# A change to a kernel

A Trainium2 kernel in raw Bass. Each change is traced through the code before it is run; then its result is given, and at the end why.

## The inputs

From the reference program:

~~~python
kernel_name = 'mk_cond_resid_d2_seqx_r2_135c8f'
~~~

The reference program's inputs, by name, type and shape:

~~~text
x: float32 [64, 128, 2048]
itok_B_0_15: int32 [64]
itok_B_78_3631: int32 [64]
L0_cond_weights: float32 [16, 128, 128]
L1_cond_log_dt: float32 [128]
L1_cond_C: float32 [128, 64, 2]
L1_cond_log_A_real: float32 [128, 64]
L1_cond_A_imag: float32 [128, 64]
L1_cond_D: float32 [128]
~~~

## The kernel

This version passes the check below. Parts that the changes do not touch are left out, as marked.

~~~python
import math
from contextlib import ExitStack
import concourse.bass as bass
from concourse import mybir
F32 = mybir.dt.float32
F16 = mybir.dt.float16
I32 = mybir.dt.int32
U8 = mybir.dt.uint8
ALU = mybir.AluOpType
ACT = mybir.ActivationFunctionType
P = 128
NB, H, T = 64, 128, 2048
NC = 16
# ... lines 14 to 22 stand in the diff
KS = 256.0
ROUND = 1.5 * 2.0 ** 23
TWO_PI_HI = 6.28125
TWO_PI_LO = 2 * math.pi - TWO_PI_HI
LN2_HI = 0.693359375
# ... lines 28 to 35 stand in the diff
LOOPS = (PAIRS - 4 - PEELED + 1) // UN
def ap(t, offset, dims, parts=P, first=0):
    width = 1
    for n in t.shape[1:]:
        width *= n
    return bass.AP(t, offset + first * width, [[width, parts]] + [list(d) for d in dims])
def build(nc, x, cond, length, w_in, log_dt, c_in, log_a, a_im, d_in, out):
    u_dram = nc.dram_tensor("u_scratch", [H, ROWS, NG, Q], F32, kind="Internal")
    k_dram = nc.dram_tensor("k_scratch", [H, 2, KROW], F16, kind="Internal")
    ctx = ExitStack()
    with ctx:
        def sb(name, shape, dt, where=ctx):
            return where.enter_context(nc.sbuf_tensor(name, shape, dt))
# ... lines 49 to 56 stand in the diff
        d_col = sb("d_col", [P, 1], F32)
        ident = sb("ident", [P, P], F32)
        sign = sb("sign", [P, P], F16)
        eyes = sb("eyes", [P, 2, NM], F16)
        lam_v = sb("lam_v", [P, H, 2, 2], F16)
        mask_i = sb("mask_i", [P, Q], I32)
# ... lines 63 to 73 stand in the diff
        u_t = [sb(f"u_t{i}", [P, 2, 2, 2, NG * ROWS], F16, rows) for i in range(3)]
# ... lines 75 to 81 stand in the diff
        turns = waves[:, NS:2 * NS, :]
        wide = [sb(f"wide{i}", [P, NS, H], F32, making) for i in range(4)]
        turns_r = sb("turns_r", [P, NS, H], F32, making)
        ex = [sb(f"ex{i}", [P, 2, H], F32, making) for i in range(3)]
        ex_i = sb("ex_i", [P, 2, H], I32, making)
        nat = [sb(f"nat{i}", [P, 2 * P], F32, making) for i in range(3)]
        logs = sb("logs", [P, 2, H], F32, making)
        exps = sb("exps", [P, 2, H], F32, making)
# ... lines 90 to 99 stand in the diff
        tables.close()
        sb("making_bytes", [P, (2 * NS + 1 + 5 * NS + 2 * NS) * H + 4 * 2 * H + 3 * 2 * P + 4 * H], F32)
        k_lhs = sb("k_lhs", [P, H, 16], F32)
# ... lines 103 to 105 left out
        ai, cr, ci, dec, e_re, omega, cycles, freq = (
            sb(n, [P, H], F32) for n in ("ai", "cr", "ci", "dec", "e_re", "omega", "cycles", "freq"))
        s_re, s_im, k_a, k_b, c_top = (sb(n, [P, H], F32) for n in ("s_re", "s_im", "k_a", "k_b", "c_top"))
        k_zero = sb("k_zero", [P, 1], F32)
        k_head = sb("k_head", [P, 2, P], F16)
        k_body = [sb(f"k_body{k}", [16, 2, HT, 16], F16) for k in range(2)]
        bank = ctx.enter_context(nc.psum_tensor("bank", [P, 8, 512], F32))
        s_in = [sem(f"s_in{i}") for i in range(5)]
        s_const, s_tr, s_dve, s_pool = (sem(n) for n in ("s_const", "s_tr", "s_dve", "s_pool"))
# ... lines 115 to 124 stand in the diff
        s_ut, s_uh, s_ul = (sem(n) for n in ("s_ut", "s_uh", "s_ul"))
        s_gx, s_gs, s_gh, s_g, s_lam, s_gt, s_gte = (
            sem(n) for n in ("s_gx", "s_gs", "s_gh", "s_g", "s_lam", "s_gt", "s_gte"))
        s_st, s_sth, s_stl = (sem(n) for n in ("s_st", "s_sth", "s_stl"))
        s_out, s_y, s_ov = (sem(n) for n in ("s_out", "s_y", "s_ov"))
        block = ctx.enter_context(nc.Block())
        class Chain:
            def __init__(self, eng, s):
                self.eng, self.s, self.n = eng, s, 0
            def __call__(self, ins):
# ... lines 135 to 149 stand in the diff
        def wait(eng, s, value):
# ... lines 151 to 159 stand in the diff
            sp.dma_start(nat[0][:, NM:P], log_a[:, :]).then_inc(s_in[0], 16)
            sp.dma_start(nat[1][:, 0:NM], a_im[:, :]).then_inc(s_in[0], 16)
            sp.dma_start(nat[1][:, NM:P], a_im[:, :]).then_inc(s_in[0], 16)
            sp.dma_start(nat[2][:, 0:P], c_in.rearrange("h n c -> h (n c)")).then_inc(s_in[0], 16)
            sp.dma_start(nat[2][:, P:2 * P], c_in.rearrange("h n c -> h (n c)")).then_inc(s_in[0], 16)
# ... lines 165 to 204 stand in the diff
                sp.dma_start(u_row[c % 6][:, :, :, :].rearrange("p h g q -> p h (g q)"),
                             u_dram.ap()[bass.ds(2 * (UN * i + c), 2), :, :, :].rearrange("h p g q -> p h (g q)"))\
                    .then_inc(s_row[c % 6], 16)
            def load_toeplitz(i, c):
                wait(sp, s_out, 4 * (UN * i + c - 2))
                src = bass.AP(k_dram, (UN * i + c) * (4 * KROW), [[1, P], [KROW, 4], [1, Q]])
# ... lines 211 to 226 stand in the diff
                    load_toeplitz(0, c)
            def slot(i, c):
                if has(i, c + 2):
                    load_toeplitz(i, c + 2)
                if has(i, c + 3):
                    load_u(i, c + 3)
                if has(i, c - 1):
# ... lines 234 to 240 stand in the diff
            do(pool.memset(ident[:, :], 0.0))
            do(pool.affine_select(out=ident[:, :], in_=ident[:, :], compare_op=ALU.not_equal, fill=1.0,
                                  base=0, pattern=[[-1, P]], channel_multiplier=1))
            for n in range(NS):
                do(pool.memset(p2[:, n:n + 1], 2.0 ** n))
            do(pool.memset(quarter_turn[:, :], math.pi / 2))
            do(pool.memset(sign[:, :], 0.0))
            do(pool.memset(eyes[:, :, :], 0.0))
            for lo, fill in ((0, 1.0), (NM, -1.0)):
                part = sign[lo:lo + NM, lo:lo + NM]
                do(pool.affine_select(out=part, in_=part, compare_op=ALU.not_equal, fill=fill,
                                      base=0, pattern=[[-1, NM]], channel_multiplier=1))
                for half in range(2):
                    part = eyes[lo:lo + NM, half, :]
# ... lines 255 to 261 stand in the diff
                wait(pool, s_g, n - 1)
                for dst, ta, tb in ((g_x, a_re, b_re), (g_y, a_imt, b_imt)):
                    for h in range(2):
                        o = (2 * n + h) * 16
                        pool.tensor_tensor(out=ap(dst[r], h * Q, [[16, 16], [1, 16]]),
                                           in0=ap(ta, o, [[1, 16], [0, 16]]),
                                           in1=ap(tb, o, [[0, 16], [1, 16]]), op=MUL).then_inc(s_gx, 1)
                pool.wait_ge(s_gx, 4 * n + 4)
                pool.tensor_tensor(out=g_x[r][:, :, :], in0=g_x[r][:, :, :], in1=g_y[r][:, :, :], op=SUB)\
# ... lines 271 to 278 stand in the diff
                pool.tensor_tensor(out=lam_sb[c % 2][:, :, :, :, :].rearrange("p h a k m -> p (h a) k m"),
                                   in0=ap(eyes, 0, [[0, 4], [NM, 2], [1, NM]]),
                                   in1=ap(lam_v, 8 * n, [[2, 4], [1, 2], [0, NM]]), op=MUL).then_inc(s_lam, 1)
# ... lines 282 to 297 stand in the diff
            pe.wait_ge(s_const, 2)
            pe.wait_ge(s_in[0], 96)
            srcs = [nat[0][:, 0:P], nat[1][:, 0:P],
                    ap(nat[2], 0, [[P, 2], [2, NM]]), ap(nat[2], 1, [[P, 2], [2, NM]])]
# ... lines 302 to 329 stand in the diff
                pe.wait_ge(s_g, n + 1)
                wait(pe, s_gte, 2 * n)
                for h in range(2):
# ... lines 333 to 339 stand in the diff
                q, g, n = k // NG, k % NG, UN * i + c
                if k == 0:
                    pe.wait_ge(s_row[c % 6], 16 * (i + c // 6 + 1))
                if g == 0:
                    wait(pe, s_ul, 4 * n + q - 1)
                h, tb = q // 2, q % 2
                last = pe.transpose(bank[:, 4 + q % 2, g * P:(g + 1) * P],
                                    u_row[c % 6][:, h, g, tb * P:(tb + 1) * P], ident[:, :])
                if g == NG - 1:
                    last.then_inc(s_ut, 1)
            SPLIT = ((0, 0), (1, 0), (0, 1))
            def inputs_to_state(i, c):
                n = UN * i + c
                pe.wait_ge(s_gte, 2 * n + 2)
                pe.wait_ge(s_ul, 4 * n + 4)
                wait(pe, s_stl, 7 * n)
# ... lines 356 to 363 stand in the diff
                n = UN * i + c
                pe.wait_ge(s_lam, n + 1)
                pe.wait_ge(s_sth, 7 * n + j)
                pe.wait_ge(s_stl, 7 * n + j)
                for h in range(2):
# ... lines 369 to 385 stand in the diff
                        lhs = u[:, h, tb, a, gr * ROWS:(gr + 1) * ROWS]
                        for b in range(2 - a):
# ... lines 388 to 400 stand in the diff
            transpose_g(0, 0)
            for k in range(16):
                transpose_u(0, 0, k)
# ... lines 404 to 428 stand in the diff
            act.dma_start(w_f[:, :, :], w_in.rearrange("s c d -> c s d")).then_inc(s_in[2], 16)
            def waves_of_turns():
# ... lines 431 to 433 left out
                act.wait_ge(s_abs, 1)
                act.activation(turns, turns, ACT.Abs).then_inc(s_abs, 1)
# ... lines 436 to 460 stand in the diff
                n = UN * i + c
                act.wait_ge(s_ut, 4 * n + q + 1)
                if q == 0:
                    wait(act, s_out, 4 * (n - 2))
                act.activation(u_t[c % 3][:, q // 2, q % 2, 0, :], bank[:, 4 + q % 2, :], ACT.Copy, scale=US)\
                    .then_inc(s_uh, 1)
# ... lines 467 to 474 stand in the diff
                    act.wait_ge(s_gt, 2 * n + h + 1)
                    wait(act, s_st, 7 * (n - 1) - 6)
                    act.activation(gt_sb[c % 2][:, h, :, :, :].rearrange("p a b m -> p (a b m)"),
                                   bank[:, 6 + h, :], ACT.Copy).then_inc(s_gte, 1)
            def state_hi(i, c, j):
                n = UN * i + c
                act.wait_ge(s_st, 7 * n + j)
                if j == 1:
                    wait(act, s_out, 4 * (n - 1))
                act.activation(state(st_sb[c % 2], 0, j), new_state(j), ACT.Copy).then_inc(s_sth, 1)
            def out_evac(i, c, v):
                n = UN * i + c
# ... lines 487 to 514 stand in the diff
            do = Chain(dve, s_dve)
            def ts(o, a, s1, s2, op0, op1=None):
                do(dve.tensor_scalar(o, a, s1, s2, op0, op1) if op1 else dve.tensor_scalar(o, a, s1, None, op0))
            def tt(o, a, b, op):
                do(dve.tensor_tensor(out=o, in0=a, in1=b, op=op))
            def stt(o, a, s, b, op0, op1):
                do(dve.scalar_tensor_tensor(out=o, in0=a, scalar=s, in1=b, op0=op0, op1=op1))
            def exponential(o, v, k, r, p, ki):
                ts(r, v, 88.0, -87.0, ALU.min, ALU.max)
                ts(k, r, 1 / math.log(2.0), ROUND, MUL, ADD)
                ts(k, k, ROUND, None, SUB)
                stt(r, k, -LN2_HI, r, MUL, ADD)
                stt(r, k, -LN2_LO, r, MUL, ADD)
                ts(p, r, 1 / 5040, None, MUL)
                for d in (720, 120, 24, 6, 2, 1):
                    stt(p, p, 1 / d, r, ADD, MUL)
                ts(ki, k, 127.0, 2.0 ** 23, ADD, MUL)
                stt(o, p, 1.0, ki.bitcast(F32), ADD, MUL)
            def rsqrt(y, d, t):
                ts(y.bitcast(I32), d.bitcast(I32), -0.5, float(0x5F3759DF), MUL, ADD)
                for _ in range(3):
                    tt(t, y, y, MUL)
# ... lines 537 to 550 stand in the diff
            do(dve.tensor_copy(e_re[:, :], exps[:, 1, :]))
            tt(om, ai[:, :], dt, MUL)
            stt(dec[:, :], exps[:, 1, :], -1.0, dt, MUL, MUL)
            ts(cy, om, 1 / (2 * math.pi), ROUND, MUL, ADD)
            ts(cy, cy, ROUND, None, SUB)
            stt(om, cy, -TWO_PI_HI, om, MUL, ADD)
            stt(om, cy, -TWO_PI_LO, om, MUL, ADD)
            ts(f, om, 1 / (2 * math.pi), None, MUL)
            dve.wait_ge(s_const, 12)
            tt(turns, ap(freq, 0, [[0, NS], [1, H]]), ap(p2, 0, [[1, NS], [0, H]]), MUL)
            ts(turns_r[:, :, :], turns, ROUND, ROUND, ADD, SUB)
            do(dve.tensor_tensor(out=turns, in0=turns, in1=turns_r[:, :, :], op=SUB))
            dve.sem_inc(s_turn, 1)
            r, k, p, ki = (w[:, :, :] for w in wide)
            amp = pw_re[:, :, :]
            tt(r, ap(dec, 0, [[0, NS], [1, H]]), ap(p2, 0, [[1, NS], [0, H]]), MUL)
# ... lines 567 to 639 left out
            for lo, sg in ((0, 1.0), (NM, -1.0)):
                part = slice(lo, lo + NM)
# ... lines 642 to 647 left out
            def product(dst, p1, f1, p2_, f2, op, z0, z, hn):
                for h0 in range(0, H, hn):
# ... lines 650 to 654 left out
                    tt(v(dst, z0), v(p1, 0), fac(*f1), MUL)
                    tt(tmp, v(p2_, 0), fac(*f2), MUL)
                    tt(v(dst, z0), v(dst, z0), tmp, op)
            for re, im, s0 in ((b_re, b_imt, 0), (a_re, a_imt, 4)):
                for lv in range(4):
                    z, fr, fi = 1 << lv, (pw_re, (s0 + lv) * H), (pw_im, (s0 + lv) * H)
                    hn = min(H, 256 // z)
                    product(re, re, fr, im, fi, SUB, z, z, hn)
                    product(im, re, fi, im, fr, ADD, z, z, hn)
            product(k_lhs, a_re, (k_a, 0), a_imt, (k_b, 0), ADD, 0, 16, 16)
            for lo, re_at, im_at, sg in ((0, 0, 1, 1.0), (NM, 1, 0, -1.0)):
                part = slice(lo, lo + NM)
                for at, t, s in ((re_at, pw_re, 1.0), (im_at, pw_im, sg)):
                    hi = ap(lam_v, at, [[4, H]], NM, lo)
# ... lines 669 to 694 stand in the diff
                dve.scalar_tensor_tensor(out=t[:, q // 2, q % 2, 1, :], in0=bank[:, 4 + q % 2, :], scalar=US,
                                         in1=t[:, q // 2, q % 2, 0, :], op0=MUL, op1=SUB).then_inc(s_ul, 1)
            def state_lo(i, c, j):
                dve.wait_ge(s_sth, 7 * (UN * i + c) + j)
                dve.tensor_tensor(out=state(st_sb[c % 2], 1, j), in0=new_state(j),
                                  in1=state(st_sb[c % 2], 0, j), op=SUB).then_inc(s_stl, 1)
            def overlay(i, c, v):
                dve.wait_ge(s_y, 4 * (UN * i + c) + v + 1)
                at = 4 * (c % 2) + v
                dve.memset(pad[0:1, at:at + 1], 0.0)
                g2 = slice(2 * (v % 2), 2 * (v % 2) + 2)
                dve.copy_predicated(o_sb[2 * (c % 2) + v // 2][:, g2, :].rearrange("p g (b t) -> p (g b) t", t=P),
# ... lines 707 to 724 stand in the diff
def kernel(**inputs):
    import numpy as _np
# ... lines 727 to 740 left out
~~~

## The check

Each version is built for the chip and then run in the instruction-level simulator with its race detector on. The run must end, and the outputs must be finite and agree with the reference within bounds. A version can fail by a data race, a semaphore race, a deadlock, NaN or inf, wrong values, a read of memory that it has not written, or a refusal by the build. The simulator fills memory that was never written with NaN and refuses most reads of bytes that still belong to an earlier tile.

## Change 1, to the kernel above

~~~diff
--- before.py
+++ after.py
@@ -14,9 +14,9 @@
 NM = 64
 Q = 256
 NJ = T // Q
-BG = 16
-NG = NB // BG
-ROWS = NJ * BG
+JJ = 2
+NG = NJ // JJ
+ROWS = JJ * NB
 HT = H // 2
 NS = 9
 US = 8.0
@@ -28,8 +28,11 @@
 LN2_LO = math.log(2.0) - LN2_HI
 KROW = 3 * P
 MUL, ADD, SUB = ALU.mult, ALU.add, ALU.subtract
-TAPS = 44
+TAPS = 30
+PIECES = 5
 WAVES = 4
+XS = 6
+STAGES = 4
 PAIRS = H // 2
 UN = 6
 PEELED = 3
@@ -49,8 +52,8 @@
         def sem(name):
             return ctx.enter_context(nc.semaphore(name))
         cond_sb = sb("cond_sb", [1, NB], I32)
-        len_i = sb("len_i", [P, NG], I32)
-        len_f = sb("len_f", [P, NG], F32)
+        len_i = sb("len_i", [P, 1], I32)
+        len_f = sb("len_f", [P, NG + 1], F32)
         row_i = sb("row_i", [P, 1], I32)
         row_f = sb("row_f", [P, 1], F32)
         pad = sb("pad", [P, 8], F32)
@@ -63,11 +66,11 @@
         mask = sb("mask", [P, NG, Q], U8)
         a_re, a_imt = (sb(f"alpha_{n}", [P, H, 16], F32) for n in ("re", "im"))
         b_re, b_imt = (sb(f"beta_{n}", [P, H, 16], F32) for n in ("re", "im"))
-        w_f = sb("w_f", [P, NC, H], F32)
         mixing = ExitStack()
-        x_f = [sb(f"x_f{i}", [P, T], F32, mixing) for i in range(4)]
-        stage = [sb(f"stage{i}", [P, NJ, 2, Q], F32, mixing) for i in range(3)]
-        w_buf = [sb(f"w_buf{i}", [P, H], F32, mixing) for i in range(4)]
+        w_f = sb("w_f", [P, NC, H], F32, mixing)
+        x_f = [sb(f"x_f{i}", [P, T], F32, mixing) for i in range(XS)]
+        stage = [sb(f"stage{i}", [P, JJ, NG, Q], F32, mixing) for i in range(STAGES)]
+        w_buf = [sb(f"w_buf{i}", [P, H], F32, mixing) for i in range(XS)]
         mixing.close()
         rows = ExitStack()
         u_row = [sb(f"u_row{i}", [P, 2, NG, Q], F32, rows) for i in range(6)]
@@ -75,7 +78,7 @@
         o_sb = [sb(f"o_sb{i}", [P, NG, Q], F32, rows) for i in range(4)]
         rows.close()
         top = ExitStack()
-        sb("mixing_bytes", [P, max(4 * T + 3 * NJ * 2 * Q + 4 * H,
+        sb("mixing_bytes", [P, max((XS + STAGES) * T + (XS + NC) * H,
                                    6 * 2 * NG * Q + 3 * 4 * NG * ROWS + 4 * NG * Q)], F32)
         making = ExitStack()
         waves = sb("waves", [P, 2 * NS + 1, H], F32, making)
@@ -90,10 +93,10 @@
         pw_re, pw_im = (sb(f"pw_{n}", [P, NS, H], F32, making) for n in ("re", "im"))
         making.close()
         tables = ExitStack()
-        st_sb = [sb(f"st_sb{i}", [P, 2, 2, NG, NJ, BG], F16, tables) for i in range(2)]
+        st_sb = [sb(f"st_sb{i}", [P, 2, 2, NG * ROWS], F16, tables) for i in range(2)]
         g_x = [sb(f"g_x{i}", [P, 2, Q], F32, tables) for i in range(2)]
         g_y = [sb(f"g_y{i}", [P, 2, Q], F32, tables) for i in range(2)]
-        g_sb = [sb(f"g_sb{i}", [P, 2, 2, Q], F16, tables) for i in range(3)]
+        g_sb = [sb(f"g_sb{i}", [P, 2, 2, Q], F16, tables) for i in range(6)]
         gt_sb = [sb(f"gt_sb{i}", [P, 2, 2, 2, P], F16, tables) for i in range(2)]
         lam_sb = [sb(f"lam_sb{i}", [P, 2, 2, 2, NM], F16, tables) for i in range(2)]
         toep = [sb(f"toep{i}", [P, 2, 2, Q], F16, tables) for i in range(3)]
@@ -115,10 +118,10 @@
         s_turn, s_wave, s_abs, s_wi = (sem(n) for n in ("s_turn", "s_wave", "s_abs", "s_wi"))
         s_tab, s_msk, s_zero = (sem(n) for n in ("s_tab", "s_msk", "s_zero"))
         s_km, s_kh, s_kl, s_kd = (sem(n) for n in ("s_km", "s_kh", "s_kl", "s_kd"))
-        s_x = [sem(f"s_x{i}") for i in range(4)]
-        s_w = [sem(f"s_w{i}") for i in range(4)]
+        s_x = [sem(f"s_x{i}") for i in range(XS)]
+        s_w = [sem(f"s_w{i}") for i in range(XS)]
         s_mm, s_ev = sem("s_mm"), sem("s_ev")
-        s_us = [sem(f"s_us{i}") for i in range(3)]
+        s_us = [sem(f"s_us{i}") for i in range(STAGES)]
         s_row = [sem(f"s_row{i}") for i in range(6)]
         s_store = [sem(f"s_store{i}") for i in range(4)]
         s_t = [sem(f"s_t{i}") for i in range(3)]
@@ -135,15 +138,13 @@
                 ins.then_inc(self.s, 1)
                 self.n += 1
                 self.eng.wait_ge(self.s, self.n)
-        def batch(n):
-            return (n % NG) * BG + n // NG
         def slots(eng, body):
             for c in range(PEELED):
                 body(0, c)
             with eng.Fori(0, LOOPS) as i:
                 for c in range(PEELED, PEELED + UN):
                     body(i, c)
-            for c in range(UN * LOOPS + PEELED, PAIRS + 1):
+            for c in range(UN * LOOPS + PEELED, PAIRS + 2):
                 body(0, c)
         def has(i, c):
             return not isinstance(i, int) or 0 <= c < PAIRS
@@ -151,9 +152,9 @@
             if not isinstance(value, int) or value > 0:
                 eng.wait_ge(s, value)
         def state(t, part, j):
-            return ap(t, part * NG * ROWS + j * BG, [[2 * NG * ROWS, 2], [ROWS, NG], [1, BG]])
+            return ap(t, part * NG * ROWS + j * NB, [[2 * NG * ROWS, 2], [1, NB]])
         def new_state(j):
-            return bank[:, 0:2, (j - 1) * NB:j * NB].rearrange("p h (g b) -> p h g b", b=BG)
+            return bank[:, 0:2, (j - 1) * NB:j * NB]
         @block.sync
         def _(sp):
             sp.dma_start(nat[0][:, 0:NM], log_a[:, :]).then_inc(s_in[0], 16)
@@ -165,40 +166,32 @@
             sp.dma_start(cond_sb[:, :], cond.rearrange("(a b) -> a b", a=1)).then_inc(s_in[3], 16)
             sp.dma_start(logs[:, 0, :], log_dt.partition_broadcast(P)).then_inc(s_in[1], 16)
             def load_x(n):
-                wait(sp, s_mm, n - 3)
-                sp.dma_start(x_f[n % 4][:, :], x[batch(n), :, :]).then_inc(s_x[n % 4], 16)
+                wait(sp, s_mm, n - XS + 1)
+                sp.dma_start(x_f[n % XS][:, :], x[n, :, :]).then_inc(s_x[n % XS], 16)
             def load_w(n):
-                sel = sp.value_load(cond_sb[0:1, batch(n):batch(n) + 1], min_val=0, max_val=NC - 1)
-                wait(sp, s_mm, n - 3)
-                sp.dma_start(w_buf[n % 4][:, :], ap(w_f, sel * H, [[1, H]])).then_inc(s_w[n % 4], 16)
-            def store_u(m):
-                sp.wait_ge(s_ev, 4 * (m + 1))
-                dst = bass.AP(u_dram, (m // 2 * NG + m % 2 * 2) * Q,
-                              [[ROWS * NG * Q, H], [BG * NG * Q, NJ], [1, 2 * Q]])
-                sp.dma_start(dst, stage[m % 3][:, :, :, :].rearrange("p j g t -> p j (g t)")).then_inc(s_us[m % 3], 16)
-            for n in range(4):
+                sel = sp.value_load(cond_sb[0:1, n:n + 1], min_val=0, max_val=NC - 1)
+                wait(sp, s_mm, n - XS + 1)
+                sp.dma_start(w_buf[n % XS][:, :], ap(w_f, sel * H, [[1, H]])).then_inc(s_w[n % XS], 16)
+            def store_u(n):
+                sp.wait_ge(s_ev, 2 * (n + 1))
+                dst = bass.AP(u_dram, n * NG * Q, [[ROWS * NG * Q, H], [NB * NG * Q, JJ], [1, NG * Q]])
+                sp.dma_start(dst, stage[n % STAGES][:, :, :, :].rearrange("p j a t -> p j (a t)"))\
+                    .then_inc(s_us[n % STAGES], 16)
+            for n in range(XS):
                 load_x(n)
-            for j in range(NJ):
-                sp.dma_start(len_i[j * BG:(j + 1) * BG, :], length.rearrange("(g b) -> b g", b=BG),
+            sp.wait_ge(s_in[3], 16)
+            sp.wait_ge(s_wi, 1)
+            for n in range(XS):
+                load_w(n)
+            for j in range(JJ):
+                sp.dma_start(len_i[j * NB:(j + 1) * NB, :], length.rearrange("(b a) -> b a", a=1),
                              allow_slow_non_contiguous=True).then_inc(s_in[4], 16)
             sp.dma_start(d_col[:, :], d_in.rearrange("(h a) -> h a", a=1)).then_inc(s_in[4], 16)
-            sp.wait_ge(s_in[3], 16)
-            sp.wait_ge(s_wi, 1)
-            for n in range(4):
-                load_w(n)
             for n in range(NB):
-                if n + 4 < NB:
-                    load_x(n + 4)
-                    load_w(n + 4)
-                if n % 2:
-                    store_u(n // 2)
-                if n == TAPS + 4:
-                    for k in range(2):
-                        sp.wait_ge(s_kl, k + 1)
-                        for part in range(2):
-                            dst = bass.AP(k_dram, (2 * HT * k + part) * KROW + P, [[16, 16], [2 * KROW, HT], [1, 16]])
-                            sp.dma_start(dst, k_body[k][:, part, :, :]).then_inc(s_kd, 16)
-                    sp.dma_start(k_dram.ap()[:, :, 0:P], k_head[:, :, :]).then_inc(s_kd, 16)
+                if 1 <= n <= NB - XS:
+                    load_x(n + XS - 1)
+                    load_w(n + XS - 1)
+                store_u(n)
             def load_u(i, c):
                 if c >= 6 or not isinstance(i, int):
                     sp.wait_ge(s_ov, 4 * (UN * i + c - 5))
@@ -211,16 +204,16 @@
                 sp.dma_start(toep[c % 3][:, :, :, :].rearrange("p h a t -> p (h a) t"), src)\
                     .then_inc(s_t[c % 3], 16)
             def store_out(i, c):
-                for v in range(4):
-                    wait(sp, s_ov, 4 * (UN * i + c) + v + 1)
-                    for g in (2 * (v % 2), 2 * (v % 2) + 1):
-                        dst = bass.AP(out.tensor, (2 * (UN * i + c) + v // 2) * T + g * (BG * H * T),
-                                      [[Q, NJ], [H * T, BG], [1, Q]])
-                        sp.dma_start(dst, o_sb[2 * (c % 2) + v // 2][:, g, :])\
-                            .then_inc(s_store[2 * (c % 2) + v // 2], 16)
+                for h in range(2):
+                    o = 2 * (c % 2) + h
+                    sp.wait_ge(s_ov, 4 * (UN * i + c) + 2 * h + 2)
+                    for j in range(JJ):
+                        dst = bass.AP(out.tensor, (2 * (UN * i + c) + h) * T + j * Q,
+                                      [[H * T, NB], [JJ * Q, NG], [1, Q]])
+                        sp.dma_start(dst, o_sb[o][j * NB:(j + 1) * NB, :, :]).then_inc(s_store[o], 16)
             sp.wait_ge(s_kd, 80)
-            for r in range(3):
-                sp.wait_ge(s_us[r], 16 * len(range(r, NB // 2, 3)))
+            for r in range(STAGES):
+                sp.wait_ge(s_us[r], 16 * len(range(r, NB, STAGES)))
             for c in range(3):
                 load_u(0, c)
                 if c < 2:
@@ -234,7 +227,7 @@
                     store_out(i, c - 1)
             slots(sp, slot)
             for o in range(4):
-                sp.wait_ge(s_store[o], 64 * (PAIRS // 2))
+                sp.wait_ge(s_store[o], 32 * (PAIRS // 2))
         @block.gpsimd
         def _(pool):
             do = Chain(pool, s_const)
@@ -255,7 +248,7 @@
                     do(pool.affine_select(out=part, in_=part, compare_op=ALU.not_equal, fill=1.0,
                                           base=0, pattern=[[-1, NM]], channel_multiplier=1))
             do(pool.iota(mask_i[:, :], pattern=[[1, Q]], base=0, channel_multiplier=0))
-            do(pool.iota(row_i[:, :], pattern=[[0, 1]], base=0, channel_multiplier=Q // BG))
+            do(pool.iota(row_i[:, :], pattern=[[0, 1]], base=0, channel_multiplier=Q // NB))
             pool.sem_inc(s_msk, 1)
             def outer(i, c):
                 r, n = c % 2, UN * i + c
@@ -271,8 +264,8 @@
                     .then_inc(s_gs, 1)
             def outer_lo(i, c):
                 pool.wait_ge(s_gh, UN * i + c + 1)
-                pool.tensor_tensor(out=g_sb[c % 3][:, :, 1, :], in0=g_x[c % 2][:, :, :],
-                                   in1=g_sb[c % 3][:, :, 0, :], op=SUB).then_inc(s_g, 1)
+                pool.tensor_tensor(out=g_sb[c % 6][:, :, 1, :], in0=g_x[c % 2][:, :, :],
+                                   in1=g_sb[c % 6][:, :, 0, :], op=SUB).then_inc(s_g, 1)
             def make_lambda(i, c):
                 n = UN * i + c
                 wait(pool, s_st, 7 * (n - 1))
@@ -282,16 +275,27 @@
             pool.wait_ge(s_tab, 1)
             do2 = Chain(pool, s_pool)
             for t in st_sb:
-                do2(pool.memset(t[:, :, :, :, 0, :], 0.0))
+                do2(pool.memset(t[:, :, :, 0:NB], 0.0))
             pool.sem_inc(s_zero, 1)
-            outer(0, 0)
-            make_lambda(0, 0)
-            outer_lo(0, 0)
+            for c in range(2):
+                outer(0, c)
+                if c == 0:
+                    make_lambda(0, 0)
+                outer_lo(0, c)
+            for k in range(2):
+                pool.wait_ge(s_kl, 2 * k + 2)
+                for part in range(2):
+                    dst = bass.AP(k_dram, (2 * HT * k + part) * KROW + P, [[16, 16], [2 * KROW, HT], [1, 16]])
+                    pool.dma_start(dst, k_body[k][:, part, :, :]).then_inc(s_kd, 16)
+            pool.wait_ge(s_kl, PIECES)
+            pool.dma_start(k_dram.ap()[:, :, 0:P], k_head[:, :, :]).then_inc(s_kd, 16)
             def slot(i, c):
+                if has(i, c + 2):
+                    outer(i, c + 2)
                 if has(i, c + 1):
-                    outer(i, c + 1)
                     make_lambda(i, c + 1)
-                    outer_lo(i, c + 1)
+                if has(i, c + 2):
+                    outer_lo(i, c + 2)
             slots(pool, slot)
         @block.tensor
         def _(pe):
@@ -302,28 +306,30 @@
             for k, src in enumerate(srcs):
                 last = pe.transpose(bank[:, 4 + k, 0:P], src, ident[:, :])
             last.then_inc(s_tr, 1)
-            def taps():
-                pe.wait_ge(s_tab, 1)
-                pe.wait_ge(s_ev, 2 * TAPS)
-                for h in range(H):
-                    last = pe.matmul(bank[0:16, h // 32, (h % 32) * 16:(h % 32 + 1) * 16],
-                                     k_lhs[:, h, :], b_re[:, h, :], start=True, stop=True)
-                    if h == HT - 1:
-                        last.then_inc(s_km, 1)
-                last = pe.matmul(bank[:, 4, 0:1], c_top[:, :], b_re[:, 0, 0:1], start=True, stop=True)
+            def taps(piece, b):
+                if piece == 0:
+                    pe.wait_ge(s_tab, 1)
+                if piece < PIECES - 1:
+                    for h in range(32):
+                        last = pe.matmul(bank[0:16, b, h * 16:(h + 1) * 16], k_lhs[:, 32 * piece + h, :],
+                                         b_re[:, 32 * piece + h, :], start=True, stop=True)
+                else:
+                    last = pe.matmul(bank[:, b, 0:1], c_top[:, :], b_re[:, 0, 0:1], start=True, stop=True)
                 last.then_inc(s_km, 1)
             for n in range(NB):
-                if n == TAPS:
-                    taps()
-                    pe.wait_ge(s_kl, 2)
                 if n == 1:
                     pe.wait_ge(s_dve, 4)
-                pe.wait_ge(s_x[n % 4], 16 * (n // 4 + 1))
-                pe.wait_ge(s_w[n % 4], 16 * (n // 4 + 1))
                 wait(pe, s_ev, 2 * (n - 1))
-                for k in range(4):
-                    last = pe.matmul(bank[:, 4 * (n % 2) + k, :], w_buf[n % 4][:, :],
-                                     x_f[n % 4][:, k * 512:(k + 1) * 512], start=True, stop=True)
+                piece = n - TAPS
+                if 0 <= piece < PIECES:
+                    taps(piece, 4 * (n % 2))
+                pe.wait_ge(s_x[n % XS], 16 * (n // XS + 1))
+                pe.wait_ge(s_w[n % XS], 16 * (n // XS + 1))
+                for k in (1, 2, 3, 0):
+                    if k == 0 and 0 <= piece < PIECES:
+                        pe.wait_ge(s_kl, piece + 1)
+                    last = pe.matmul(bank[:, 4 * (n % 2) + k, :], w_buf[n % XS][:, :],
+                                     x_f[n % XS][:, k * 512:(k + 1) * 512], start=True, stop=True)
                 last.then_inc(s_mm, 1)
             def transpose_g(i, c):
                 n = UN * i + c
@@ -333,7 +339,7 @@
                     for tb in range(2):
                         for part in range(2):
                             last = pe.matmul(bank[:, 6 + h, (2 * tb + part) * P:(2 * tb + part + 1) * P],
-                                             g_sb[c % 3][:, h, part, (1 - tb) * P:(2 - tb) * P], sign[:, :],
+                                             g_sb[c % 6][:, h, part, (1 - tb) * P:(2 - tb) * P], sign[:, :],
                                              start=True, stop=True)
                     last.then_inc(s_gt, 1)
             def transpose_u(i, c, k):
@@ -356,8 +362,7 @@
                 for h in range(2):
                     for m, (tb, (a, b)) in enumerate((tb, ab) for tb in range(2) for ab in SPLIT):
                         last = pe.matmul(bank[:, h, 0:(NJ - 1) * NB], gt_sb[c % 2][:, h, tb, a, :],
-                                         ap(u_t[c % 3], ((2 * h + tb) * 2 + b) * NG * ROWS,
-                                            [[BG, NJ - 1], [ROWS, NG], [1, BG]]),
+                                         u_t[c % 3][:, h, tb, b, 0:(NJ - 1) * NB],
                                          start=(m == 0), stop=(m == 5))
                 last.then_inc(s_st, 1)
             def advance(i, c, j):
@@ -369,17 +374,20 @@
                     for m, (a, b) in enumerate(SPLIT):
                         last = pe.matmul(bank[:, h, j * NB:(j + 1) * NB],
                                          lam_sb[c % 2][:, h, a, :, :].rearrange("p k m -> p (k m)"),
-                                         st_sb[c % 2][:, h, b, :, j, :], start=False, stop=(m == 2),
+                                         st_sb[c % 2][:, h, b, j * NB:(j + 1) * NB], start=False, stop=(m == 2),
                                          skip_group_check=True)
                 last.then_inc(s_st, 1)
             def out_part(i, c, k, between):
                 h, gr, n = k // NG, k % NG, UN * i + c
-                u, g, t, st = u_t[c % 3], g_sb[c % 3], toep[c % 3], st_sb[c % 2]
+                u, g, t, st = u_t[c % 3], g_sb[c % 6], toep[c % 3], st_sb[c % 2]
                 y, col = 2 + (k // 2) % 2, (gr % 2) * Q
                 if k == 0:
                     pe.wait_ge(s_t[c % 3], 16 * (2 * i + c // 3 + 1))
                 if k % 2 == 0:
                     wait(pe, s_y, 4 * n + k // 2 - 1)
+                if h == 0:
+                    pe.wait_ge(s_sth, 7 * n + JJ * gr + 1)
+                    pe.wait_ge(s_stl, 7 * n + JJ * gr + 1)
                 first = True
                 for tb in range(2):
                     for a in range(2):
@@ -388,13 +396,13 @@
                             pe.matmul(bank[:, y, col + tb * P:col + Q], lhs, t[:, h, b, 0:Q - tb * P],
                                       start=first, stop=False, skip_group_check=True)
                             if first:
-                                between(0)
+                                between(2 * k)
                             first = False
                 for m, (a, b) in enumerate(SPLIT):
-                    last = pe.matmul(bank[:, y, col:col + Q], st[:, h, a, gr, :, :].rearrange("p j b -> p (j b)"),
+                    last = pe.matmul(bank[:, y, col:col + Q], st[:, h, a, gr * ROWS:(gr + 1) * ROWS],
                                      g[:, h, b, :], start=False, stop=(m == 2), skip_group_check=True)
-                    if m < 2:
-                        between(1 + m)
+                    if m == 0:
+                        between(2 * k + 1)
                 if k % 2 == 1:
                     last.then_inc(s_out, 1)
             pe.wait_ge(s_ev, 2 * NB)
@@ -404,25 +412,21 @@
             pe.wait_ge(s_zero, 1)
             def slot(i, c):
                 now, before, after = has(i, c), has(i, c - 1), has(i, c + 1)
-                if now:
-                    inputs_to_state(i, c)
+                def between(k):
+                    if after:
+                        transpose_u(i, c + 1, k)
                 for k in range(8):
-                    def between(m):
-                        at = 3 * k + m
-                        if after and at < 16:
-                            transpose_u(i, c + 1, at)
-                    if k == 6 and after:
+                    if k == 2 and now:
+                        inputs_to_state(i, c)
+                    if k == 5 and after:
                         transpose_g(i, c + 1)
                     if before:
-                        if k == 0:
-                            wait(pe, s_sth, 7 * (UN * i + c))
-                            wait(pe, s_stl, 7 * (UN * i + c))
                         out_part(i, c - 1, k, between)
                     else:
-                        for m in range(3):
-                            between(m)
-                    if now and k < NJ - 2:
-                        advance(i, c, k + 1)
+                        between(2 * k)
+                        between(2 * k + 1)
+                    if now and k >= 2:
+                        advance(i, c, k - 1)
             slots(pe, slot)
         @block.scalar
         def _(act):
@@ -436,25 +440,21 @@
                 act.wait_ge(s_abs, 2)
                 act.activation(turns, turns, ACT.Sin, scale=-6.283185, bias=quarter_turn[:, 0:1])\
                     .then_inc(s_wave, 1)
-            def taps_hi(shot):
-                act.wait_ge(s_km, shot + 1)
-                act.activation(k_body[shot][:, 0, :, :].rearrange("p h a -> p (h a)"),
-                               bank[0:16, 2 * shot:2 * shot + 2, :].rearrange("p a b -> p (a b)"), ACT.Copy)\
-                    .then_inc(s_kh, 1)
+            def taps_hi(piece, b):
+                act.wait_ge(s_km, piece + 1)
+                half = slice(32 * (piece % 2), 32 * (piece % 2) + 32)
+                act.activation(k_body[piece // 2][:, 0, half, :].rearrange("p h a -> p (h a)"),
+                               bank[0:16, b, :], ACT.Copy).then_inc(s_kh, 1)
             act.wait_ge(s_const, 12)
             for n in range(NB):
-                if n == TAPS:
-                    taps_hi(0)
-                    taps_hi(1)
+                if TAPS <= n < TAPS + PIECES - 1:
+                    taps_hi(n - TAPS, 4 * (n % 2))
                 act.wait_ge(s_mm, n + 1)
-                m = n // 2
-                if n % 2 == 0:
-                    wait(act, s_us[m % 3], 16 * (m // 3))
-                for k in range(2):
-                    act.activation(stage[m % 3][:, 4 * k:4 * k + 4, n % 2, :].rearrange("p j (b t) -> p j b t", t=P),
-                                   bank[:, 4 * (n % 2) + 2 * k:4 * (n % 2) + 2 * k + 2, :]
-                                   .rearrange("p a (j b t) -> p (a j) b t", b=2, t=P)[:, :, :, ::-1],
-                                   ACT.Copy).then_inc(s_ev, 1)
+                wait(act, s_us[n % STAGES], 16 * (n // STAGES))
+                mixed = bank[:, 4 * (n % 2):4 * (n % 2) + 4, :].rearrange("p a (j b t) -> p j a b t", b=2, t=P)
+                for j in range(JJ):
+                    act.activation(stage[n % STAGES][:, j, :, :].rearrange("p a (b t) -> p a b t", t=P),
+                                   mixed[:, j, :, :, ::-1], ACT.Copy).then_inc(s_ev, 1)
                 if n == WAVES:
                     waves_of_turns()
             def u_hi(i, c, q):
@@ -467,8 +467,8 @@
             def g_hi(i, c):
                 n = UN * i + c
                 act.wait_ge(s_gs, n + 1)
-                wait(act, s_out, 4 * (n - 2))
-                act.activation(g_sb[c % 3][:, :, 0, :], g_x[c % 2][:, :, :], ACT.Copy).then_inc(s_gh, 1)
+                wait(act, s_out, 4 * (n - 4))
+                act.activation(g_sb[c % 6][:, :, 0, :], g_x[c % 2][:, :, :], ACT.Copy).then_inc(s_gh, 1)
             def evac_gt(i, c):
                 n = UN * i + c
                 for h in range(2):
@@ -487,28 +487,30 @@
                 o = 2 * (c % 2) + v // 2
                 act.wait_ge(s_out, 4 * n + v + 1)
                 if v % 2 == 0 and (c >= 2 or not isinstance(i, int)):
-                    act.wait_ge(s_store[o], 64 * (UN // 2 * i + c // 2))
+                    act.wait_ge(s_store[o], 32 * (UN // 2 * i + c // 2))
                 act.activation(o_sb[o][:, 2 * (v % 2):2 * (v % 2) + 2, :].rearrange("p g t -> p (g t)"),
                                bank[:, 2 + v % 2, :], ACT.Copy, scale=1.0 / (US * KS)).then_inc(s_y, 1)
             g_hi(0, 0)
+            g_hi(0, 1)
             evac_gt(0, 0)
-            for q in range(4):
+            for q in range(3):
                 u_hi(0, 0, q)
             def slot(i, c):
-                now, before, after = has(i, c), has(i, c - 1), has(i, c + 1)
-                for what in ("s1", "s2", "s3", "u0", "o0", "s4", "u1", "s5", "u2", "o1", "g", "s6", "s7",
-                             "u3", "o2", "t", "o3"):
-                    k = int(what[1:] or 0)
-                    if what[0] == "s" and now:
-                        state_hi(i, c, k)
-                    if what[0] == "u" and after:
-                        u_hi(i, c + 1, k)
-                    if what[0] == "o" and before:
-                        out_evac(i, c - 1, k)
-                    if what[0] == "g" and after:
-                        g_hi(i, c + 1)
-                    if what[0] == "t" and after:
-                        evac_gt(i, c + 1)
+                for what, of, k in (("s", c - 1, 7), ("u", c, 3), ("o", c - 2, 3), ("g", c + 2, 0), ("u", c + 1, 0),
+                                    ("o", c - 1, 0), ("s", c, 1), ("s", c, 2), ("u", c + 1, 1), ("s", c, 3),
+                                    ("o", c - 1, 1), ("s", c, 4), ("t", c + 1, 0), ("s", c, 5), ("u", c + 1, 2),
+                                    ("s", c, 6), ("o", c - 1, 2)):
+                    if has(i, of):
+                        if what == "s":
+                            state_hi(i, of, k)
+                        elif what == "u":
+                            u_hi(i, of, k)
+                        elif what == "o":
+                            out_evac(i, of, k)
+                        elif what == "g":
+                            g_hi(i, of)
+                        else:
+                            evac_gt(i, of)
             slots(act, slot)
         @block.vector
         def _(dve):
@@ -537,14 +539,14 @@
                     tt(t, t, d, MUL)
                     ts(t, t, -0.5, 1.5, MUL, ADD)
                     tt(y, y, t, MUL)
+            dve.wait_ge(s_in[2], 16)
+            dve.wait_ge(s_const, 2)
+            dve.tensor_tensor(out=w_f[:, :, :], in0=w_f[:, :, :], in1=ap(ident, 0, [[0, NC], [1, P]]), op=ADD)\
+                .then_inc(s_wi, 1)
             dve.wait_ge(s_tr, 1)
             do(dve.tensor_copy(logs[:, 1, :], bank[:, 4, 0:P]))
             for k, t in enumerate((ai, cr, ci)):
                 do(dve.tensor_copy(t[:, :], bank[:, 5 + k, 0:P]))
-            dve.wait_ge(s_in[2], 16)
-            dve.wait_ge(s_const, 2)
-            dve.tensor_tensor(out=w_f[:, :, :], in0=w_f[:, :, :], in1=ap(ident, 0, [[0, NC], [1, P]]), op=ADD)\
-                .then_inc(s_wi, 1)
             dve.wait_ge(s_in[1], 16)
             exponential(exps[:, :, :], logs[:, :, :], *(t[:, :, :] for t in ex), ex_i[:, :, :])
             dt, om, cy, f = exps[:, 0, :], omega[:, :], cycles[:, :], freq[:, :]
@@ -669,26 +671,29 @@
                     ts(hi, t[part, NS - 1, :], s, None, MUL)
                     stt(ap(lam_v, 2 + at, [[4, H]], NM, lo), t[part, NS - 1, :], s, hi, MUL, SUB)
             dve.sem_inc(s_tab, 1)
-            dve.wait_ge(s_in[4], 16 * (NJ + 1))
-            do(dve.tensor_copy(len_f[:, :], len_i[:, :]))
+            dve.wait_ge(s_in[4], 16 * (JJ + 1))
+            do(dve.tensor_copy(len_f[:, NG:NG + 1], len_i[:, :]))
             ts(d_col[:, :], d_col[:, :], KS, KS, MUL, ADD)
             dve.wait_ge(s_msk, 1)
-            ts(row_i[:, :], row_i[:, :], NJ * Q - Q, None, ALU.bitwise_and)
+            ts(row_i[:, :], row_i[:, :], Q, None, ALU.bitwise_and)
             do(dve.tensor_copy(row_f[:, :], row_i[:, :]))
+            tt(len_f[:, NG:NG + 1], len_f[:, NG:NG + 1], row_f[:, :], SUB)
             for g in range(NG):
-                tt(len_f[:, g:g + 1], len_f[:, g:g + 1], row_f[:, :], SUB)
+                ts(len_f[:, g:g + 1], len_f[:, NG:NG + 1], float(-g * JJ * Q), None, ADD)
                 ts(mask[:, g, :], mask_i[:, :], len_f[:, g:g + 1], None, ALU.is_ge)
-            for shot in range(2):
-                dve.wait_ge(s_kh, shot + 1)
-                do(dve.tensor_tensor(out=k_body[shot][:, 1, :, :].rearrange("p h a -> p (h a)"),
-                                     in0=bank[0:16, 2 * shot:2 * shot + 2, :].rearrange("p a b -> p (a b)"),
-                                     in1=k_body[shot][:, 0, :, :].rearrange("p h a -> p (h a)"), op=SUB))
-                if shot:
-                    do(dve.memset(k_head[:, :, :], 0.0))
-                    tt(k_zero[:, 0:1], bank[:, 4, 0:1], d_col[:, :], ADD)
-                    do(dve.tensor_copy(k_head[:, 0, P - 1:P], k_zero[:, 0:1]))
-                    tt(k_head[:, 1, P - 1:P], k_zero[:, 0:1], k_head[:, 0, P - 1:P], SUB)
-                dve.sem_inc(s_kl, 1)
+            for piece in range(PIECES - 1):
+                dve.wait_ge(s_kh, piece + 1)
+                half = slice(32 * (piece % 2), 32 * (piece % 2) + 32)
+                dve.tensor_tensor(out=k_body[piece // 2][:, 1, half, :].rearrange("p h a -> p (h a)"),
+                                  in0=bank[0:16, 4 * ((TAPS + piece) % 2), :],
+                                  in1=k_body[piece // 2][:, 0, half, :].rearrange("p h a -> p (h a)"), op=SUB)\
+                    .then_inc(s_kl, 1)
+            do(dve.memset(k_head[:, :, :], 0.0))
+            dve.wait_ge(s_km, PIECES)
+            tt(k_zero[:, 0:1], bank[:, 4 * ((TAPS + PIECES - 1) % 2), 0:1], d_col[:, :], ADD)
+            do(dve.tensor_copy(k_head[:, 0, P - 1:P], k_zero[:, 0:1]))
+            tt(k_head[:, 1, P - 1:P], k_zero[:, 0:1], k_head[:, 0, P - 1:P], SUB)
+            dve.sem_inc(s_kl, 1)
             def u_lo(i, c, q):
                 dve.wait_ge(s_uh, 4 * (UN * i + c) + q + 1)
                 t = u_t[c % 3]
@@ -707,18 +712,19 @@
                                     mask[:, g2, :].rearrange("p g (b t) -> p (g b) t", t=P),
                                     u_row[c % 6][:, v // 2, g2, :].rearrange("p g (b t) -> p (g b) t", t=P)[:, :, ::-1])\
                     .then_inc(s_ov, 1)
-            for q in range(4):
+            for q in range(3):
                 u_lo(0, 0, q)
             def slot(i, c):
-                now, before, after = has(i, c), has(i, c - 1), has(i, c + 1)
-                for what in ("s1", "s2", "s3", "u0", "o0", "s4", "u1", "s5", "u2", "o1", "s6", "s7", "u3", "o2", "o3"):
-                    k2 = int(what[1:])
-                    if what[0] == "s" and now:
-                        state_lo(i, c, k2)
-                    if what[0] == "u" and after:
-                        u_lo(i, c + 1, k2)
-                    if what[0] == "o" and before:
-                        overlay(i, c - 1, k2)
+                for what, of, k in (("s", c - 1, 7), ("u", c, 3), ("o", c - 2, 3), ("u", c + 1, 0), ("o", c - 1, 0),
+                                    ("s", c, 1), ("s", c, 2), ("s", c, 3), ("u", c + 1, 1), ("s", c, 4),
+                                    ("o", c - 1, 1), ("s", c, 5), ("u", c + 1, 2), ("s", c, 6), ("o", c - 1, 2)):
+                    if has(i, of):
+                        if what == "s":
+                            state_lo(i, of, k)
+                        elif what == "u":
+                            u_lo(i, of, k)
+                        else:
+                            overlay(i, of, k)
             slots(dve, slot)
 _INS = ["x", "itok_B_0_15", "itok_B_78_3631", "L0_cond_weights", "L1_cond_log_dt", "L1_cond_C",
         "L1_cond_log_A_real", "L1_cond_A_imag", "L1_cond_D"]
~~~

### Trace

1. The diff in order.
 - Constants: `JJ = 2`, `NG = NJ // JJ` = 4, `ROWS = JJ * NB` = 128; TAPS 30, PIECES 5, XS 6, STAGES 4.
 - Buffers: `len_i`, `len_f`; `w_f` moved into `mixing`; six `x_f`/`w_buf`, four `stage`, six `g_sb`; `st_sb` flat.
 - `slots` tail runs to PAIRS + 2; `state`, `new_state` re-indexed.
 - SP: loads, `store_u` per n, length loads, `store_out` by halves, no tap DMAs.
 - Pool: iota multiplier, `outer` two ahead, tap DMAs.
 - PE: taps in five pieces, waits on `s_kl`, `out_part` waits on `s_sth`/`s_stl`, new slot order.
 - ACT: `taps_hi`, the evacuation, slot table.
 - DVE: `w_f` add earlier, mask, pieces, slot table.

2. Space and aliasing. Mixing holds 10·2048 + 22·128 = 23296 words, and `mixing_bytes` takes that maximum; rows need 12288 + 6144 + 4096 = 22528. Formerly 22528 plus 2048 for `w_f`, so the total shrinks. Printed tables sum to 8192+4096+4096+12288+4096+2048+6144 = 40960 bytes, under `making_bytes` of 51200. Can `u_row` land on `w_f` still being read? `load_u(0, 0)` follows the `s_us` waits; the last `store_u` waits `s_ev` 128, after `s_mm` 64, after every `s_w`. All `w_f`, `x_f`, `w_buf` reads are then finished, and the stage reads are covered by `s_us` 256 each.

3. Mixing loads. The prologue loads n = 0..5. At n = 1 `load_x(6)` waits `s_mm` 1, so slot 0 is free; at n = 58 `load_x(63)` waits 58, so mix 57 (slot 3) is done. PE waits `16 * (n // XS + 1)`, one DMA per slot in flight. `load_w` needs `s_wi`; DVE now adds identity before `s_tr`, needing only `s_in[2]` and `s_const` 2. No cycle. That add is outside the `s_dve` chain, so PE's `wait_ge(s_dve, 4)` still means the four bank copies.

4. Layout. Banks hold 2048 times as a·512 + j·256 + b·128 + t, and `mixed[:, j, :, :, ::-1]` has three free dimensions matching the stage view. `store_u` puts j at row j·64 + n. After transposition, column g·128 + j·64 + b = (2g+j)·64 + b, so columns 0:448 are blocks 0..6 as `inputs_to_state` reads. `store_out` writes b·H·T + h·T + j·256 + a·512, consistent. The mask: 4p & 256 is 256 exactly for p ≥ 64, and `len_f[g]` subtracts g·512. Correct.

5. Stage reuse. ACT waits `s_us[n % STAGES]` 16·(n//4), i.e. store n−4 landed. PE waits `s_ev` 2(n−1), evacuation n−2, before touching banks 4·(n%2)...

6. Taps. n = 30: PE holds banks 0-3 after `s_ev` 58, and writes bank 0 with 32 products of 16 columns. ACT, after evacuating 29, waits `s_km` 1 and reads bank 0; DVE waits `s_kh` 1 and reads it; PE fills banks 1, 2, 3, then waits `s_kl` 1 before bank 0. Can PE collide with a reader? The order (1, 2, 3, 0) plus that wait keeps it apart; the Trainium skill says different banks run clean. n = 34: one column in bank 0, DVE waits `s_km` 5, reads bank 4·(34%2) = 0, and releases `s_kl` 5 after chained writes. `k_body[piece // 2]` halves of 32 heads cover all 128.

7. Tap DMAs on Pool. They wait `s_kl` 2, 4, 5; ACT's half is ordered through `s_kh`. Five DMAs give 80, the value SP awaits. Could Pool be stuck first? `outer_lo(0, 0)` needs `s_gh` 1, which ACT gives only after its mixing loop; that loop needs PE, DVE and SP's stores, none of which now wait on Pool's DMAs. `g_hi(0, 0)`, `g_hi(0, 1)` then alternate with Pool's `outer`. This closes. Each body DMA is 16·64 runs of 32 bytes, a plain copy legal on that queue.

8. `g_sb` reuse. `g_hi` n waits `s_out` 4(n−4), pairs through n−5; slot n%6 last served n−6. `outer(n)` waits `s_g` n−1, so `g_x[n%2]` has been read by `outer_lo(n-2)`, which waited for ACT too.

9. PE slot c in the steady state.
 - k=0,1: out of c−1, transposes 0..3 of c+1; the first needs `s_ul` 4c+3, from slot c−1.
 - k=2: `inputs_to_state(c)` needs `s_ul` 4c+4 and `s_stl` 7c. DVE's first two entries are state (c−1,7) and `u_lo(c,3)`; ACT's match, fed by slot c−1 work. No cycle.
 - `advance(1)` needs state 1: ACT reaches it after `u(c+1,0)` (transposes 0..3) and `o(c-1,0)` (outs k=0,1), both earlier on PE.
 - `advance(3)` at k=4: ACT passed `u(c+1,1)`, transposes 4..7 by k=3.
 - k=4 transposes need `s_ul` 4(c+1)+1, already reachable; k=6 needs +2, from DVE's `u(c+1,1)` after state 3.
 - `advance(5)` at k=6: ACT's `t` entry needs `transpose_g(c+1)`, issued at k=5.
 - `advance(6)` at k=7: `u(c+1,2)` needs transposes 8..11, done at k=5.
 ACT's `g` entry needs Pool `outer(c+2)`, which waits only on Pool's own past. Closed.

10. State reads in `out_part`. Group gr reads blocks 2gr and 2gr+1; the wait is 7n + 2gr + 1, covering the last. h = 1 follows gr = 3's wait. State 7 is ACT's and DVE's first entry in the next slot. `state_hi(c,1)` waits `s_out` 4(c−1), so `st_sb[c%2]` is free of pair c−2.

11. PSUM in the pipeline. Does PE write banks 0,1 while they are read? `advance(j)` waits both `s_sth` and `s_stl` 7n+j, and inputs wait 7n. Banks 2,3: k=2 waits `s_y` 4n, k=4 waits 4n+1, matching `o(c-2,3)` first and `o(c-1,0)`. Banks 4,5: `s_ul` 4n+q−1 frees the user two back.

12. Ends. LOOPS = 9 covers slots 3..56; the tail runs 57..65. Slot 64 does out of 63 and its state 7; slot 65 evacuates and overlays (63,3). SP at slot 64 waits `s_ov` 256, met in slot 65 of DVE. In slot 0, ACT and DVE finish `u(0,3)` left out of the prologue. Stores total 32·32 per `o`, as the final wait says; `out_evac` waits 32·(n//2), the previous same-parity pair.

13. SP queue. Slot c waits `s_out` 4c, then `s_ov` 4c for storing c−1; PE slot c+1 needs `u(c+2)` and `toep` c, loaded in slots c−1 and c−2. ACT's `s_store` wait in slot c+1 is for c−2, stored in slot c−1. No cycle. Lines 567 to 639 are left out, but the diff does not touch them.

14. Weighing. No fault was found. The riskiest new access is the tap product in a mixing bank beside ACT and DVE readers, closed by `pe.wait_ge(s_kl, piece + 1)` before k = 0; next is `w_f` under `u_row`, closed by the `s_us` waits. The forecast is a pass.

Verdict before the run: it passes the check (chance of passing: 85 in 100).

### Result

The version passed the check. It also gave the right result on a Trainium2 chip.

## Why change 1 passed

A near version deadlocked:

~~~text
DeadlockException: Deadlock detected!
simulate(): machine quiescent with 34 timeline(s) still parked — deadlock:
  core 0 I-1410: parked on SemWait { wait: SyncWait { sync_type: semaphore, id: 164, ant_name: Some("s_out"), wait_mode: sem_ge_imm, wait_value: Some(4), wait_reg: None }, receive_overhead_ns: 0 }
  core 0 I-1916: parked on SemWait { wait: SyncWait { sync_type: semaphore, id: 156, ant_name: Some("s_gh"), wait_mode: sem_ge_imm, wait_value: Some(4), wait_reg: None }, receive_overhead_ns: 35 }
[cut]
~~~

From that version to this one:

~~~diff
--- before.py
+++ after.py
@@ -468,5 +468,5 @@
                 n = UN * i + c
                 act.wait_ge(s_gs, n + 1)
-                wait(act, s_out, 4 * (n - 2))
+                wait(act, s_out, 4 * (n - 4))
                 act.activation(g_sb[c % 6][:, :, 0, :], g_x[c % 2][:, :, :], ACT.Copy).then_inc(s_gh, 1)
             def evac_gt(i, c):
~~~

The weakest place is the wait in `g_hi`. In slot c ACT runs `("g", c + 2, 0)` before `("u", c + 1, 0)`, `("o", c - 1, 0)` and `("s", c, 1)`. With `wait(act, s_out, 4 * (n - 4))` it asks for pairs through c-3, which PE finished in slot c-2. That also covers reuse: `g_sb[c % 6]` last served pair n-6.

The near version waits `4 * (n - 2)`. In slot 1, n = 3, so ACT needs `s_out` 4, all of pair 0. PE emits that pair in the same slot. After parts 0 and 1 `s_out` is 1; at k = 2 `advance(1)` needs `s_sth` 8, which comes from a `state_hi` queued on ACT behind `g`. Part 4 would also need `s_y` 1, likewise behind it. So ACT and PE wait on each other, and Pool waits behind ACT.

The message shows an `s_out` 4 wait, without naming the engine: it fits ACT's `g_hi` for pair 3, and also SP's `load_toeplitz(0, 3)`, which waits for the same count. It also shows an `s_gh` 4 wait, which fits Pool's `outer_lo` for pair 3 (`UN * i + c + 1`). The park of PE in `advance` is likely, since that part of the list is cut. The rule comes from the code: a wait must not need work that is fed by later entries of its own queue.

The trace in hindsight. The forecast was right. Step 8 carries the deciding number, "waits `s_out` 4(n−4), pairs through n−5", but uses it only for buffer reuse. Step 9 lists the `g` entry's need of Pool's `outer(c+2)` and leaves out its `s_out` wait, so the point where the near version stops was not tested for a cycle; with n = c+2 it asks for 4(c-2), finished on PE in slot c-2. Step 14 ranked the taps and `w_f` above it. The pass settles in the simulator the doubts of steps 6, 7 and 9 to 13; the chip's right result is its own evidence. Step 13 set aside lines 567 to 639, which are left out.

To carry over. When a change moves a conversion one pair earlier in an engine's queue, test its buffer-reuse wait twice: for the last reader of that slot, and for whether the awaited count needs entries that now stand later in the same queue.
